# A change to a kernel

A Trainium2 kernel in raw Bass. Each change is traced through the code before it is run; then its result is given, and at the end why.

## The inputs

The reference program's inputs, by name, type and shape:

~~~text
x: float32 [50000, 128]
src: int32 [25000]
dst: int32 [25000]
edge_attr3_4x1: float32 [25000, 4, 1]
edge_attr_70: float32 [25000, 70]
L0_gnn_Wf: float32 [449, 128]
L0_gnn_bf: float32 [128]
L0_gnn_Wq: float32 [128, 128]
L0_gnn_Wk: float32 [128, 128]
L0_gnn_Wa: float32 [128, 1]
L0_gnn_Wu: float32 [128, 128]
L0_gnn_bu: float32 [128]
~~~

## The kernel

This version passes the check below. Parts that the changes do not touch are left out, as marked.

~~~python
from contextlib import ExitStack
import concourse.bass as bass
from concourse import mybir
F32 = mybir.dt.float32
F16 = mybir.dt.float16
I32 = mybir.dt.int32
ALU = mybir.AluOpType
ACT = mybir.ActivationFunctionType
N = 50000
E = 25000
D = 128
H = 4
HF = D // H
EF = 65
Q = 4
ST = Q * 128
NS = -(-E // ST)
NT = NS * Q
NP = NT * 128
HALF = NT // 2
TAIL = E - (NT - 1) * 128
ZP, ZR = 96, 11
ROWS = NS * ZP * ZR
ZK = 7
NZ = NS // ZK
assert NZ * ZK == NS
assert ROWS >= N + ST
AW = D + 4
XW = D + 1
EPS = 1e-5
C = 392
M = 128 * C
ZROW = M
UR = ZROW + 8
B = 8
NB = C // B
CH = C // 2
SN = 512
SHIFT = 15
BIAS = 256
EP, EC = 125, 200
PAD_CODE = (N + BIAS) << SHIFT
PAD = 2.0 ** ((PAD_CODE >> 23) - 127) * (1 + (PAD_CODE & 0x7FFFFF) / 2.0 ** 23)
HI = 98
HG = 4
NHG = 2 * EC // HG
HR = 8
CODES = 25
R = 6
NCH = (N // 128) // R
NMAIN = NCH * R * 128
NREST = N - NMAIN
FLIPS = {k: 2 if k == 9 else 1 for k in range(1, 17)}
EARLY = [(k, j) for k in range(1, 10) for j in range(k - 1, -1, -1)]
PER_STEP = 9
TURN0 = len(EARLY) // PER_STEP
TURNS = 14
HIST0 = TURN0 + TURNS - 1
GROUPS = 4
HISTN = NHG // GROUPS
NSUM = 10
AHEAD = 9
def sort_before(k):
    return 1 + sum(FLIPS[i] + 2 * i + (2 if i >= 10 else 0) for i in range(1, k))
def sort_at(k):
    return k * (k - 1) // 2 % 2
def turn_at(q):
    k = 10 + q // 2
    n = sort_before(k) + FLIPS[k]
    if q % 2 == 0:
        return k, sort_at(k), n
    return k, (sort_at(k) + 1 + k - 9) % 2, n + 1 + 2 * (k - 9)
def build(nc, x, src, dst, e_in, ea_in, Wf, bf, Wq, Wk, Wa, Wu, bu, out):
    key_rows = nc.dram_tensor("key_rows", (NP,), I32).ap()
    agg = nc.dram_tensor("agg", (ROWS, AW), F32).ap()
    x1 = nc.dram_tensor("x1", (N, XW), F32).ap()
    edge_d = nc.dram_tensor("edge_d", (E, 8), F32).ap()
    sorted_d = nc.dram_tensor("sorted_d", (128 * SN,), F32).ap()
    row_of = nc.dram_tensor("row_of", (HI * 512,), I32).ap()
    u = [nc.dram_tensor(f"u{i}", (UR, D), F32).ap() for i in range(3)]
    total = [nc.dram_tensor(f"total{i}", (UR, D), F32).ap() for i in range(3)]
    with ExitStack() as ctx:
        def sb(name, shape, dt=F32, stage=None):
            return (stage or ctx).enter_context(nc.sbuf_tensor(name, shape, dt))
        def sem(name):
            return ctx.enter_context(nc.semaphore(name))
        psum = ctx.enter_context(nc.psum_tensor("psum", [128, 4096], F32))
# ... lines 88 to 91 left out
        after = sb("after", [128, 128])
# ... lines 93 to 98 left out
        before = sb("before", [128, Q, ST])
# ... lines 100 to 104 left out
        cont = sb("cont", [128, C])
# ... lines 106 to 189 left out
        DECODE = HIST0 + 5
        PREFIX = HIST0 + 1 + HISTN
        with nc.Block() as block:
            @block.sync
            def _(sp):
# ... lines 195 to 217 left out
                for s in range(NS):
# ... lines 219 to 237 left out
                    sp.dma_start(key_row[par][:, :], key_rows[s * ST:(s + 1) * ST]
                                 .rearrange("(o n) -> o n", o=1).to_broadcast([128, ST])).then_inc(row_in[par], 16)
                    if s == 2:
                        sp.dma_start(wu[:, :], Wu[:, :]).then_inc(w_in, 16)
# ... lines 242 to 266 left out
            def _(g):
# ... lines 268 to 273 left out
                def scatter(s):
                    g.wait_ge(sc_done, s + 1)
                    g.wait_ge(r_copied, s + 1)
                    if s >= 1:
                        g.wait_ge(scat[(s - 1) % 2], ((s - 1) // 2 + 1) * 64)
                    else:
                        g.wait_ge(agg_zeroed, (NZ + 4) * 16)
                    for j in range(Q):
                        g.indirect_dma_start(agg[:, :], bass.IndirectOffsetOnAxis(
                            ap=sc_idx[:, s * Q + j:s * Q + j + 1], axis=0),
                            summed[s % NSUM][:, j, :], None, compute_op=ALU.add).then_inc(scat[s % 2], 16)
                g.wait_ge(key_set, 2)
                put_away = 0
# ... lines 287 to 308 left out
            def _(pe):
# ... lines 310 to 319 left out
                def add_up(s):
                    pe.wait_ge(same_set, s + 1)
                    pe.wait_ge(z_ready, s + 1)
                    if s >= 1:
                        pe.wait_ge(r_copied, s)
                    for b in range(Q):
                        for a in range(Q):
                            t = pe.matmul(r_bank[b // 2][:, b % 2 * AW:(b % 2 + 1) * AW],
                                          same[s % 2][:, a, b * 128:(b + 1) * 128], za[s % 2][:, a, :],
                                          start=(a == 0), stop=(a == Q - 1))
                    t.then_inc(r_done, 1)
                def turn(q):
                    k, a, n = turn_at(q)
                    pe.wait_ge(srt_set, n)
                    for i in range(4):
                        c = slice(i * 128, (i + 1) * 128)
                        t = pe.transpose(side[:, c], srt[a][:, c], ident[:, :])
                    t.then_inc(srt_turned, 1)
                def count(n):
                    pe.wait_ge(hi_set, n + 1)
                    pe.wait_ge(lo_set, (n + 1) * HG)
                    for i in range(HG):
                        t = pe.matmul(side[0:HI, :], hot_hi[n % HR][:, i, :], sign_lo[n % HR][:, i, :],
                                      start=(n == 0 and i == 0), stop=(n == NHG - 1 and i == HG - 1))
                    t.then_inc(counted, 1)
                for s in range(NS):
                    i = s % 3
                    pe.wait_ge(x_in[i], (s // 3 + 1) * 128)
                    pe.wait_ge(attr_in[i], s // 3 * 16 + (48 if s == NS - 1 else 16))
                    if s == 0:
                        pe.wait_ge(key_set, 1)
# ... lines 351 to 385 left out
            def _(act):
# ... lines 387 to 390 left out
                for s in range(NZ):
                    act.dma_start(agg[s * ZK * ZP * ZR:(s + 1) * ZK * ZP * ZR, :]
                                  .rearrange("(b p r) w -> p b (r w)", p=ZP, r=ZR),
                                  zero[:, :].unsqueeze(1).to_broadcast([ZP, ZK, ZR * AW])).then_inc(agg_zeroed, 16)
                for t in (*u, total[2]):
                    act.dma_start(t[ZROW:UR, :], zero[0:UR - ZROW, 0:D]).then_inc(agg_zeroed, 16)
                def copy_sums(s):
                    act.wait_ge(r_done, s + 1)
                    if s >= NSUM:
                        act.wait_ge(scat[s % 2], ((s - NSUM) // 2 + 1) * 64)
                    act.copy(summed[s % NSUM][:, 0:2, :], r_bank[0][:, 0:2 * AW].rearrange("p (j w) -> p j w", j=2)
                             ).then_inc(half_copied, 1)
                    act.wait_ge(half_copied, s + 1)
                    act.copy(summed[s % NSUM][:, 2:4, :], r_bank[1][:, 0:2 * AW].rearrange("p (j w) -> p j w", j=2)
                             ).then_inc(r_copied, 1)
                def signs(s, i0, i1):
                    if not HIST0 <= s < HIST0 + HISTN:
                        return
                    for i in range(i0, i1):
                        n = (s - HIST0) * GROUPS + i // HG
                        c = n * HG + i % HG
                        if i % HG == 0 and n >= HR:
                            act.wait_ge(counted, n - HR + 1)
                        act.activation(sign_lo[n % HR][:, i % HG, :], pos[0:EP, :], ACT.Sign, bias=lo_up[:, c:c + 1]
                                       ).then_inc(lo_set, 1)
# ... lines 416 to 437 left out
            def _(v):
# ... lines 439 to 449 left out
                v.tensor_copy(rows_f[:, :, :], rows_i[:, :, :, :].rearrange("r d h c -> r (d h) c")
                              ).then_inc(rows_f_set, 1)
                v.tensor_scalar(spare[:, :], part[:, :], float(N), None, ALU.add).then_inc(const_set, 1)
                v.tensor_scalar(after[:, :], pos[:, 0:128], part[:, 0:1], None, ALU.is_gt).then_inc(const_set, 1)
                v.wait_ge(key_t_done, 1)
# ... lines 455 to 461 left out
                v.tensor_scalar(wqk_t[:, 1, :], side[:, 128:256], wa[:, 0:1], float(D) ** -0.5,
                                ALU.mult, ALU.mult).then_inc(w_tc, 1)
                v.tensor_tensor(w_src[:, 0, :], w_raw[:, 0, :], w_raw[:, 2, :], ALU.add).then_inc(w_set, 1)
                v.tensor_tensor(w_dst[:, :], w_raw[:, 1, :], w_raw[:, 2, :], ALU.subtract).then_inc(w_set, 1)
                v.wait_ge(w_m, 1)
# ... lines 467 to 477 left out
                def codes():
# ... lines 479 to 494 left out
                    v.tensor_copy(hi_f[:, :], part_of[:, 0, :]).then_inc(code_set, 1)
                    v.tensor_scalar(lo_up[:, :], part_of[:, 1, :], -1.0, 0.5, ALU.mult, ALU.add).then_inc(code_set, 1)
                    v.tensor_scalar(ends_i[:, :, :], ends_f[:, :, :], float(BIAS), None, ALU.add).then_inc(code_set, 1)
                    v.wait_ge(code_set, 24)
                    v.tensor_scalar(ends_i[:, :, :], ends_i[:, :, :], SHIFT, None, ALU.logical_shift_left
                                    ).then_inc(code_set, 1)
                    v.tensor_tensor(edge_t[:, :, 0], ends_f[:, 0, :], ends_f[:, 1, :], ALU.add).then_inc(edge_set, 1)
                    v.wait_ge(iota_done, 3)
                    v.wait_ge(code_set, CODES)
                    v.tensor_tensor(srt_i[0:EP, 0:2 * EC].rearrange("p (d c) -> p d c", d=2), ends_i[:, :, :],
                                    id_i[0:EP, :, :], ALU.bitwise_or).then_inc(srt_set, 1)
                def compare(a, s, n):
                    v.wait_ge(srt_set, n)
                    lo, hi = (srt[a][:, :].rearrange("p (g t s) -> p g t s", t=2, s=s)[:, :, i, :] for i in range(2))
                    lo_out, hi_out = (srt[1 - a][:, :].rearrange("p (g t s) -> p g t s", t=2, s=s)[:, :, i, :]
                                      for i in range(2))
                    v.tensor_tensor(lo_out, lo, hi, ALU.min).then_inc(srt_set, 1)
                    v.tensor_tensor(hi_out, lo, hi, ALU.max).then_inc(srt_set, 1)
# ... lines 513 to 530 left out
                def sort_some(s):
                    if s < TURN0:
# ... lines 533 to 536 left out
                        if s == TURN0 - 1:
                            flip(10)
                        return
                    q = s - TURN0
                    k, a, n = turn_at(q)
                    v.wait_ge(srt_turned, q + 1)
                    v.tensor_copy(srt[1 - a][:, :], side[:, :]).then_inc(srt_set, 1)
                    bits = range(k - 10, -1, -1) if q % 2 == 0 else range(8, -1, -1)
                    for i, j in enumerate(bits):
                        compare((1 - a + i) % 2, 2 ** j, n + 1 + 2 * i)
                    if q % 2 == 1 and k < 16:
                        flip(k + 1)
                def high_parts(s):
                    for n in range((s - HIST0) * GROUPS, (s - HIST0 + 1) * GROUPS):
                        if n >= HR:
                            v.wait_ge(counted, n - HR + 1)
                        v.tensor_tensor(hot_hi[n % HR][:, :, :],
                                        pos[0:EP, 0:HI].unsqueeze(1).to_broadcast([EP, HG, HI]),
                                        hi_f[:, n * HG:(n + 1) * HG].unsqueeze(2).to_broadcast([EP, HG, HI]),
                                        ALU.is_equal).then_inc(hi_set, 1)
                def take_counts():
                    v.wait_ge(counted, NHG)
                    v.tensor_copy(balance[:, :], side[0:HI, :]).then_inc(cnt_set, 1)
                    v.wait_ge(cnt_set, 1)
                    v.tensor_scalar(cum[:, :], balance[:, :], balance[:, 511:512], 0.5, ALU.add, ALU.mult
                                    ).then_inc(cnt_set, 1)
                    v.wait_ge(cnt_set, 2)
                    v.tensor_copy(cnt[:, 0:1], cum[:, 0:1]).then_inc(cnt_set, 1)
                    v.tensor_tensor(cnt[:, 1:512], cum[:, 1:512], cum[:, 0:511], ALU.subtract).then_inc(cnt_set, 1)
                def rows_of_nodes():
                    v.wait_ge(base_done, 1)
                    v.tensor_copy(base_sb[:, :], side[0:HI, 0:1]).then_inc(cnt_set, 1)
                    v.wait_ge(cnt_set, 5)
                    v.tensor_scalar(end_row[:, :], cum[:, :], base_sb[:, 0:1], -1.0, ALU.add, ALU.add
                                    ).then_inc(cnt_set, 1)
                    v.tensor_scalar(empty[:, :], cnt[:, :], 0.0, None, ALU.is_equal).then_inc(cnt_set, 1)
                    v.wait_ge(cnt_set, 7)
                    v.tensor_scalar(to_zero[:, :], end_row[:, :], -1.0, float(ZROW), ALU.mult, ALU.add
                                    ).then_inc(cnt_set, 1)
                    v.wait_ge(cnt_set, 8)
                    v.tensor_tensor(to_zero[:, :], to_zero[:, :], empty[:, :], ALU.mult).then_inc(cnt_set, 1)
                    v.wait_ge(cnt_set, 9)
                    v.tensor_tensor(row_i[:, :], end_row[:, :], to_zero[:, :], ALU.add).then_inc(row_set, 1)
                def decode():
                    v.wait_ge(code_in, 16)
# ... lines 582 to 584 left out
                    v.wait_ge(code_set, CODES + 1)
                    v.tensor_scalar(keyf[:, :], code[:, :], -float(BIAS), None, ALU.add).then_inc(dec_set, 1)
                    v.wait_ge(dec_set, 2)
                    v.tensor_scalar(key0[:, :], ones[:, 0:128], keyf[:, 0:1], None, ALU.mult).then_inc(dec_set, 1)
                    v.memset(cont[:, 0:1], 0.0)
                    v.tensor_tensor(cont[:, 1:C], keyf[:, 1:C], keyf[:, 0:C - 1], ALU.is_equal)
                    v.scalar_tensor_tensor(in_first[:, :], keyf[:, :], keyf[:, 0:1], ones[:, 0:C], ALU.is_equal, ALU.mult,
                                           accum_out=first_n[:, :]).then_inc(dec_set, 1)
                    v.wait_ge(dec_set, 4)
                    v.tensor_scalar(first_n[:, :], first_n[:, :], -1.0, None, ALU.add).then_inc(dec_set, 1)
                    v.wait_ge(dec_set, 5)
                    v.tensor_scalar(is_end[:, :], pos[:, 0:C], first_n[:, 0:1], None, ALU.is_equal)
                    v.scalar_tensor_tensor(first_idx[:, :], part[:, 0:1], float(C), first_n[:, :], ALU.mult, ALU.add)
                    v.wait_ge(e_in_sem, 16)
                    v.tensor_copy(edge_t[:, :, 1:1 + H], e_raw[:, :, :]).then_inc(edge_set, 1)
                def chains():
                    v.wait_ge(key0_done, 1)
                    v.scalar_tensor_tensor(chain[:, :], side[:, 128:256], keyf[:, C - 1:C], after[:, :],
                                           ALU.is_equal, ALU.mult).then_inc(dec_set, 1)
                for s in range(NS):
                    i, par = s % 3, s % 2
                    tile = slice(s * Q, (s + 1) * Q)
                    v.wait_ge(attr_in[i], s // 3 * 16 + (48 if s == NS - 1 else 16))
                    v.tensor_scalar(mask[:, :], attr[i][:, :, 0], 8.0, None, ALU.is_lt).then_inc(mask_set, 1)
                    v.wait_ge(row_in[par], s // 2 * 16 + 16)
# ... lines 610 to 636 left out
                    v.wait_ge(ex_set, s + 1)
                    v.scalar_tensor_tensor(act_f[:, :], b_h[:, :], 0.0, ex[:, :], ALU.max, ALU.add
                                           ).then_inc(act_set, 1)
                    v.wait_ge(act_set, s * (Q + 1) + 1)
                    v.wait_ge(mask_set, s + 1)
                    for j in range(Q):
                        c = slice(j * 128, (j + 1) * 128)
                        v.tensor_scalar(act_f[:, c], act_f[:, c], -1.0, mask[:, j:j + 1], ALU.add, ALU.mult
                                        ).then_inc(act_set, 1)
                    v.wait_ge(act_set, s * (Q + 1) + Q + 1)
                    v.wait_ge(n_earlier, s + 1)
                    for j in range(Q):
                        c = slice(j * 128, (j + 1) * 128)
                        v.tensor_tensor_reduce(junk[:, 0, c], b_t[:, c], act_f[:, c], 1.0, 0.0, ALU.mult, ALU.add,
                                               logit[:, j:j + 1]).then_inc(logit_set, 1)
                    v.scalar_tensor_tensor(sc_tmp[:, tile], key[:, tile], -1.0, spare[:, :], ALU.mult, ALU.add
                                           ).then_inc(sc_set, 1)
                    v.wait_ge(sc_set, s * 2 + 1)
                    v.scalar_tensor_tensor(sc_tmp[:, tile], earlier[:, tile], 0.0, sc_tmp[:, tile], ALU.is_gt, ALU.mult
                                           ).then_inc(sc_set, 1)
                    v.wait_ge(sc_set, s * 2 + 2)
                    v.tensor_tensor(sc_idx[:, tile], sc_tmp[:, tile], key[:, tile], ALU.add).then_inc(sc_done, 1)
                    v.wait_ge(exp_set, s + 1)
                    v.tensor_copy(za[par][:, :, D], att[:, :]).then_inc(att_put, 1)
                    v.wait_ge(att_put, s + 1)
                    v.tensor_tensor(za[par][:, :, 0:D], act_f[:, :].rearrange("p (j f) -> p j f", j=Q),
                                    exp_att[:, :].unsqueeze(2).to_broadcast([128, Q, D]), ALU.mult
                                    ).then_inc(z_ready, 1)
        held.close()
        far_i = sb("far_i", [128, C], I32)
        far_row = sb("far_row", [128, C], I32)
        wt = psum[:, 1024:1024 + C * H].rearrange("p (c h) -> p c h", h=H)
        inv_even = psum[:, 1024 + C * H:1024 + C * H + C * H // 2].rearrange("p (c h) -> p c h", h=H)
        inv_odd = sb("inv_odd", [128, C // 2, H])
        carry = bank[1][:, 0:D]
        inv_first = sb("inv_first", [128, H])
# ... lines 673 to 691 left out
        shift = [sb(f"shift{i}", [128, R], F32, held) for i in range(4)]
        def shape(s):
            return (NREST, 1) if s == NCH else (128, R)
        def chunk(a, s, w):
            if s == NCH:
                return a[NMAIN:N, 0:w].rearrange("(p r) f -> p r f", r=1)
            v = a[0:NMAIN, 0:w].rearrange("(p c r) f -> p c r f", p=128, r=R)[:, s, :, :]
            return v
        def norm_sems(tag):
            return (*(sem(tag + n) for n in ("res_set", "stat_set", "mv_set", "log_set", "rstd_set", "shift_set",
                                             "normed_set")), [sem(f"{tag}written{i}") for i in range(2)])
        def moments(v, s, sems):
            P, RR = shape(s)
            res_set, stat_set, mv_set, log_set, rstd_set, shift_set, normed_set, written = sems
            v.wait_ge(res_set, s + 1)
            for r in range(RR):
                t = v.bn_stats(stats[0:P, r, :], res[s % 4][0:P, r, :])
            t.then_inc(stat_set, 1)
            v.wait_ge(stat_set, s + 1)
            for r in range(RR):
                t = v.bn_aggr(mv[s % 4][0:P, r, :], stats[0:P, r, :])
            t.then_inc(mv_set, 1)
        def root(act, s, sems):
            P, RR = shape(s)
            res_set, stat_set, mv_set, log_set, rstd_set, shift_set, normed_set, written = sems
            act.wait_ge(mv_set, s + 1)
            act.activation(log_v[s % 2][0:P, 0:RR], mv[s % 4][0:P, 0:RR, 1], ACT.Ln, bias=eps_t[0:P, 0:1]
                           ).then_inc(log_set, 1)
            act.wait_ge(log_set, s + 1)
            act.activation(rstd[s % 4][0:P, 0:RR], log_v[s % 2][0:P, 0:RR], ACT.Exp, scale=-0.5).then_inc(rstd_set, 1)
        def shifts(v, s, sems):
            P, RR = shape(s)
            res_set, stat_set, mv_set, log_set, rstd_set, shift_set, normed_set, written = sems
            v.wait_ge(rstd_set, s + 1)
            v.scalar_tensor_tensor(shift[s % 4][0:P, 0:RR], mv[s % 4][0:P, 0:RR, 0], -1.0, rstd[s % 4][0:P, 0:RR],
                                   ALU.mult, ALU.mult).then_inc(shift_set, 1)
        def scale(act, s, sems, rows=None):
            P, RR = shape(s)
# ... lines 730 to 733 left out
            for r in range(RR):
                t = act.activation(normed[s % 2][0:P, r, 0:D], res[s % 4][0:P, r, :], ACT.Identity,
                                   bias=shift[s % 4][0:P, r:r + 1], scale=rstd[s % 4][0:P, r:r + 1])
            if rows is None:
                t.then_inc(normed_set, 1)
            else:
                at = fin_rest[:, :] if s == NCH else rows[:, s * R:s * R + R]
                act.copy(normed[s % 2][0:P, 0:RR, D].bitcast(I32), at).then_inc(normed_set, 1)
        def put(sp, s, sems, to, w=D):
            P, RR = shape(s)
            res_set, stat_set, mv_set, log_set, rstd_set, shift_set, normed_set, written = sems
            sp.wait_ge(normed_set, s + 1)
            sp.dma_start(chunk(to, s, w), normed[s % 2][0:P, 0:RR, 0:w]).then_inc(written[s % 2], 16)
        def xcv(slot, P, RR, w):
            return xc[slot][0:P, 0:RR * w].rearrange("p (r f) -> p r f", r=RR)
        chunk_in = [sem(f"n_chunk_in{i}") for i in range(4)]
        xa_t_set, decay_set, xa_set, xa_turned, node_mm = (sem("n_" + n) for n in (
            "xa_t_set", "decay_set", "xa_set", "xa_turned", "node_mm"))
        edge_in = [sem(f"n_edge_in{i}") for i in range(2)]
        far_set, far_i_set = sem("n_far_set"), sem("n_far_i_set")
        wt_set, last_done = sem("n_wt_set"), sem("n_last_done")
        n_sems = norm_sems("n_")
        n_res, n_normed, n_written = n_sems[0], n_sems[6], n_sems[7]
        def halves(s):
            return 1 if s == NCH else 2
        def node_sync(sp):
            for s in range(NCH + 1):
                P, RR = shape(s)
                if s >= 4:
                    sp.wait_ge(n_res, s - 3)
                sp.dma_start(xcv(s % 4, P, RR, D), chunk(x, s, D)).then_inc(chunk_in[s % 4], 16)
                sp.dma_start(ag[s % 4][0:P, 0:RR, :], chunk(agg, s, AW)).then_inc(chunk_in[s % 4], 16)
                if s >= 4:
                    put(sp, s - 4, n_sems, x1, XW)
            for s in range(NCH - 3, NCH + 1):
                put(sp, s, n_sems, x1, XW)
        def node_gpsimd(g):
            for c in range(C):
                g.indirect_dma_start(edge_s[:, c, :], None, edge_d[:, :], bass.IndirectOffsetOnAxis(
                    ap=edge_id[:, c:c + 1], axis=0)).then_inc(edge_in[c // CH], 16)
            for i in range(2):
                g.wait_ge(n_written[i], (NCH + 2 - i) // 2 * 16)
        def node_scalar(act):
            act.preload_act_table_set("natural_log_exp_and_others")
            for s in range(NCH + 4):
                if s <= NCH:
                    P, RR = shape(s)
# ... lines 781 to 795 left out
        def node_tensor(pe):
            for s in range(NCH + 1):
                P, RR = shape(s)
# ... lines 799 to 811 left out
                for r in range(RR):
                    o = bank[b + 2 + r // 4][0:P, r % 4 * 128:r % 4 * 128 + 128]
                    t = pe.matmul(o, xa_t[:, r * 128:r * 128 + P], wu[:, :], start=False,
                                  stop=(r % 4 == 3 or r == RR - 1))
                t.then_inc(node_mm, 1)
            pe.wait_ge(wt_set, 9)
            pe.matmul(bank[0][:, 0:H], chain[:, :], e_last[:, :], start=True, stop=True).then_inc(last_done, 1)
        def node_vector(v):
            def make_xa(s):
                P, RR = shape(s)
                v.wait_ge(decay_set, s + 1)
                if s >= 1:
                    v.wait_ge(xa_turned, s)
                for r in range(RR):
                    t = v.scalar_tensor_tensor(xa[0:P, r, :], ag[s % 4][0:P, r, 0:D],
                                               decay[0:P, s % 4, r:r + 1], xcv(s % 4, P, RR, D)[:, r, :],
                                               ALU.mult, ALU.add)
                t.then_inc(xa_set, 1)
            def make_res(s):
                P, RR = shape(s)
# ... lines 832 to 835 left out
                for h in range(halves(s)):
                    c = min(RR - 4 * h, 4)
                    t = v.tensor_tensor(res[s % 4][0:P, 4 * h:4 * h + c, :],
                                        xcv(s % 4, P, RR, D)[:, 4 * h:4 * h + c, :],
                                        bank[b + 2 + h][0:P, 0:c * 128].rearrange("p (r f) -> p r f", f=128),
                                        ALU.add)
                t.then_inc(n_res, 1)
                moments(v, s, n_sems)
# ... lines 844 to 850 left out
            for i in range(2):
                cs = slice(i * CH, (i + 1) * CH)
                v.wait_ge(edge_in[i], CH * 16)
                v.tensor_tensor(far[:, cs], edge_s[:, cs, 0], keyf[:, cs], ALU.subtract).then_inc(far_set, 1)
                v.wait_ge(far_set, i + 1)
                v.tensor_scalar(far_i[:, cs], far[:, cs], 0.0, None, ALU.max).then_inc(far_i_set, 1)
            v.memset(cross_sum[:, :], 0.0)
            v.tensor_tensor(differ[:, :], far[:, :], keyf[:, :], ALU.not_equal).then_inc(wt_set, 1)
            for h in range(H):
                v.tensor_tensor_scan(e_sum[:, h, :], cont[:, :], edge_s[:, :, 1 + h], 0.0, ALU.mult, ALU.add
                                     ).then_inc(wt_set, 1)
            v.wait_ge(wt_set, 5)
            for h in range(H):
                v.tensor_copy(e_last[:, h:h + 1], e_sum[:, h, C - 1:C]).then_inc(wt_set, 1)
            v.wait_ge(n_res, NCH + 1)
            v.tensor_tensor(wt, edge_s[:, :, 1:1 + H], differ[:, :].unsqueeze(2).to_broadcast([128, C, H]),
                            ALU.mult).then_inc(wt_set, 1)
            v.wait_ge(last_done, 1)
            v.tensor_copy(e_carry[:, :], bank[0][:, 0:H]).then_inc(wt_set, 1)
            v.wait_ge(wt_set, 11)
            for h in range(H):
                v.scalar_tensor_tensor(e_sum[:, h, :], in_first[:, :], e_carry[:, h:h + 1], e_sum[:, h, :],
                                       ALU.mult, ALU.add).then_inc(wt_set, 1)
            v.wait_ge(wt_set, 15)
            v.scalar_tensor_tensor(e_sum[:, :, :], e_sum[:, :, :], 0.0, e_sum[:, :, :],
                                   ALU.is_equal, ALU.add).then_inc(wt_set, 1)
            v.wait_ge(wt_set, 16)
            v.reciprocal(e_sum[:, :, :], e_sum[:, :, :]).then_inc(wt_set, 1)
            v.wait_ge(wt_set, 17)
            by_parity = e_sum[:, :, :].rearrange("p h (c t) -> p c h t", t=2)
            v.tensor_copy(inv_even, by_parity[:, :, :, 0])
            v.tensor_copy(inv_odd[:, :, :], by_parity[:, :, :, 1])
            for h in range(H):
                v.tensor_tensor_reduce(junk[:, h, 0:C], e_sum[:, h, :], is_end[:, :], 1.0, 0.0, ALU.mult, ALU.add,
                                       inv_first[:, h:h + 1]).then_inc(wt_set, 1)
            v.wait_ge(wt_set, 21)
        gx = [sb(f"gx{i}", [128, B * XW], F32, held) for i in range(4)]
        z_even = [sb(f"z_even{i}", [128, B // 2, D], F32, held) for i in range(2)]
        z_odd = [bank[i].rearrange("p (j f) -> p j f", f=D) for i in range(2)]
        shared = bank[7].rearrange("p (j f) -> p j f", f=D)
        last_z = sb("last_z", [128, D], F32, held)
        us = [sb(f"us{i}", [128, B, D], F32, held) for i in range(3)]
        tp = [sb(f"tp{i}", [128, B, D], F32, held) for i in range(3)]
        tn = [sb(f"tn{i}", [128, B, D], F32, held) for i in range(3)]
        cross = sb("cross", [128, D], F32, held)
        g_in = [sem(f"h_g_in{i}") for i in range(4)]
        t_in = [sem(f"h_t_in{i}") for i in range(3)]
        u_out = [sem(f"h_u_out{i}") for i in range(3)]
        t_out = [sem(f"h_t_out{i}") for i in range(3)]
        (z_set, run_set, us_set, shared_set, tn_set, row_kept, last_kept, carried, x_set, x_out) = (
            sem("h_" + n) for n in ("z_set", "run_set", "us_set", "shared_set", "tn_set", "row_kept",
                                    "last_kept", "carried", "x_set", "x_out"))
        def hop(h):
            source = x1 if h == 0 else u[h - 1]
            idx = far_i if h == 0 else far_row
            width = XW if h == 0 else D
            share = (1.0, 0.5, 1.0 / 6, 1.0 / 24)[h]
            so_far = (None, u[0], total[0], total[1])[h]
            target = total[h - 1] if h else None
            done = h * NB
            run0 = h * (C - 1)
            t0 = (h - 1) * NB
            def slot(b, m, n):
                return n * ((NB - 1 - b % m) // m + 1) + b // m
            def rows(t, b):
                return t[0:M, :].rearrange("(p c) f -> p c f", c=C)[:, b * B:(b + 1) * B, :]
            def outs(i, n):
                return slot(i, 3, n + 1) * 16
            def by_head(t):
                return t.rearrange("p j (h f) -> p j h f", h=H)
            def per_head(w):
                return w.unsqueeze(3).to_broadcast([128, B // 2, H, HF])
            def half(t, i):
                return t.rearrange("p (j t) f -> p j t f", t=2)[:, :, i, :]
            def gxv(i):
                return gx[i][:, 0:B * width].rearrange("p (j f) -> p j f", j=B)
            def hop_sync(sp):
                if h == 1:
                    sp.wait_ge(x_out, 16)
                elif h:
                    for i in range(3):
                        sp.wait_ge(t_out[i], outs(i, h - 2))
                for b in range(NB + 1):
                    if h and b < NB:
                        if h > 1 or b >= 3:
                            sp.wait_ge(tn_set, (t0 + b - 2) * 2)
                        sp.dma_start(tp[b % 3][:, :, :], rows(so_far, b)).then_inc(t_in[b % 3], 16)
                    if b >= 1:
                        k = b - 1
                        if h < 3:
                            sp.wait_ge(us_set, (done + k + 1) * 2)
                            sp.dma_start(rows(u[h], k), us[k % 3][:, :, :]).then_inc(u_out[k % 3], 16)
                        if h:
                            sp.wait_ge(tn_set, (t0 + k + 1) * 2)
                            sp.dma_start(rows(target, k), tn[k % 3][:, :, :]).then_inc(t_out[k % 3], 16)
            def hop_gpsimd(g):
                if h == 1:
                    g.wait_ge(row_kept, NB)
                for b in range(NB):
                    if b >= 4:
                        g.wait_ge(z_set, (done + b - 3) * 2)
                        if h == 0:
                            g.wait_ge(row_kept, b - 3)
                    for j in range(B):
                        c = b * B + j
                        if h == 0 and c % CH == 0:
                            g.wait_ge(far_i_set, c // CH + 1)
                        g.indirect_dma_start(gx[b % 4][:, j * width:(j + 1) * width], None, source[:, :],
                                             bass.IndirectOffsetOnAxis(ap=idx[:, c:c + 1], axis=0)
                                             ).then_inc(g_in[b % 4], 16)
                for i in range(3):
                    if h < 3:
                        g.wait_ge(u_out[i], outs(i, h))
                    else:
                        g.wait_ge(t_out[i], outs(i, 2))
                table = u[h] if h < 3 else target
                g.wait_ge(x_set, 2 * h + 1)
                g.indirect_dma_start(table[0:M, :], bass.IndirectOffsetOnAxis(ap=first_idx[:, 0:1], axis=0),
                                     (cross if h < 3 else cross_sum)[:, :], None, compute_op=ALU.add).then_inc(x_out, 16)
                g.wait_ge(x_out, h * 16 + 16)
            def hop_tensor(pe):
                pe.wait_ge(last_kept, h + 1)
                pe.matmul(carry, chain[:, :], last_z[:, :], start=True, stop=True).then_inc(carried, 1)
            def hop_scalar(act):
                if h:
                    for b in range(NB):
                        for i in range(2):
                            n = (done + b) * 2 + i
                            act.wait_ge(us_set, n + 1)
                            if b or i:
                                act.wait_ge(tn_set, (t0 + b) * 2 + i)
                            act.mul(shared, half(us[b % 3][:, :, :], i), share).then_inc(shared_set, 1)
                else:
                    for b in range(NB):
                        act.wait_ge(g_in[b % 4], (slot(b, 4, h) + 1) * B * 16)
                        act.copy(far_row[:, b * B:(b + 1) * B], gxv(b % 4)[:, :, D].bitcast(I32)
                                 ).then_inc(row_kept, 1)
            def hop_vector(v):
                def add_total(b, i):
                    if i == 0:
                        v.wait_ge(t_in[b % 3], slot(b, 3, h - 1) * 16 + 16)
                        if h > 1 or b >= 3:
                            v.wait_ge(t_out[b % 3], slot(b, 3, h - 1) * 16)
                    v.wait_ge(shared_set, (t0 + b) * 2 + i + 1)
                    v.tensor_tensor(half(tn[b % 3][:, :, :], i), shared, half(tp[b % 3][:, :, :], i), ALU.add
                                    ).then_inc(tn_set, 1)
                for b in range(NB):
                    z = (z_even[b % 2][:, :, :], z_odd[b % 2])
                    was = z_odd[1 - b % 2]
                    v.wait_ge(g_in[b % 4], (slot(b, 4, h) + 1) * B * 16)
                    w = wt[:, b * B:(b + 1) * B, :]
                    for i in range(2):
                        v.tensor_tensor(by_head(z[i]), by_head(half(gxv(b % 4)[:, :, 0:D], i)),
                                        per_head(half(w, i)), ALU.mult).then_inc(z_set, 1)
                    if h and b >= 1:
                        add_total(b - 1, 0)
                    v.wait_ge(z_set, (done + b + 1) * 2)
                    for j in range(B):
                        c = b * B + j
                        if c == 0:
                            continue
                        prev = z[(j - 1) % 2][:, (j - 1) // 2, :] if j else was[:, B // 2 - 1, :]
                        here = z[j % 2][:, j // 2, :]
                        if c >= 2:
                            v.wait_ge(run_set, run0 + c - 1)
                        v.scalar_tensor_tensor(here, prev, cont[:, c:c + 1], here, ALU.mult, ALU.add
                                               ).then_inc(run_set, 1)
                        if h and b >= 1 and j == 3:
                            add_total(b - 1, 1)
                    v.wait_ge(run_set, run0 + b * B + B - 1)
                    if b == NB - 1:
                        v.tensor_copy(last_z[:, :], z[1][:, B // 2 - 1, :]).then_inc(last_kept, 1)
                    if h < 3 and b >= 3:
                        v.wait_ge(u_out[b % 3], slot(b, 3, h) * 16)
                    if h and b >= 3:
                        v.wait_ge(shared_set, (t0 + b - 2) * 2)
                    cs = slice(b * B // 2, (b + 1) * B // 2)
                    for i, r in enumerate((inv_even[:, cs, :], inv_odd[:, cs, :])):
                        v.tensor_tensor(by_head(half(us[b % 3][:, :, :], i)), by_head(z[i]), per_head(r), ALU.mult
                                        ).then_inc(us_set, 1)
                if h:
                    add_total(NB - 1, 0)
                    add_total(NB - 1, 1)
                v.wait_ge(carried, h + 1)
                v.tensor_tensor(cross[:, :].rearrange("p (h f) -> p h f", h=H),
                                carry.rearrange("p (h f) -> p h f", h=H),
                                inv_first[:, :].unsqueeze(2).to_broadcast([128, H, HF]), ALU.mult
                                ).then_inc(x_set, 1)
                if h:
                    v.wait_ge(x_set, 2 * h)
                    v.scalar_tensor_tensor(cross_sum[:, :], cross[:, :], share, cross_sum[:, :], ALU.mult, ALU.add
                                           ).then_inc(x_set, 1)
            return hop_sync, hop_gpsimd, hop_tensor, hop_scalar, hop_vector
        hops = [hop(h) for h in range(4)]
        o_in = [sem(f"o_in{i}") for i in range(4)]
        o_row = [sem(f"o_row{i}") for i in range(4)]
        o_sems = norm_sems("o_")
        o_res, o_normed, o_written = o_sems[0], o_sems[6], o_sems[7]
        with nc.Block() as block:
            @block.sync
            def _(sp):
                node_sync(sp)
                for hop_of in hops:
                    hop_of[0](sp)
                for s in range(NCH + 1):
                    P, RR = shape(s)
                    if s >= 4:
                        sp.wait_ge(o_res, s - 3)
                    sp.dma_start(xcv(s % 4, P, RR, XW), chunk(x1, s, XW)).then_inc(o_in[s % 4], 16)
                    if s >= 4:
                        put(sp, s - 4, o_sems, out)
                for s in range(NCH - 3, NCH + 1):
                    put(sp, s, o_sems, out)
                for i in range(2):
                    sp.wait_ge(o_written[i], (NCH + 2 - i) // 2 * 16)
            @block.gpsimd
            def _(g):
                node_gpsimd(g)
                for hop_of in hops:
                    hop_of[1](g)
                for s in range(NCH + 1):
                    P, RR = shape(s)
                    if s >= 4:
                        g.wait_ge(o_res, s - 3)
                    for r in range(RR):
                        at = fin_rest[:, :] if s == NCH else fin_idx[:, s * R + r:s * R + r + 1]
                        g.indirect_dma_start(ag[s % 4][0:P, r, 0:D], None, total[2][:, :],
                                             bass.IndirectOffsetOnAxis(ap=at, axis=0)).then_inc(o_row[s % 4], 16)
            @block.scalar
            def _(act):
                node_scalar(act)
                for hop_of in hops:
                    hop_of[3](act)
                for s in range(NCH + 2):
                    if s <= NCH:
                        root(act, s, o_sems)
                    if s >= 1:
                        scale(act, s - 1, o_sems)
            @block.vector
            def _(v):
# ... lines 1091 to 1093 left out
                for s in range(NCH + 2):
                    if s <= NCH:
                        P, RR = shape(s)
# ... lines 1097 to 1100 left out
                        v.scalar_tensor_tensor(res[s % 4][0:P, 0:RR, :], xcv(s % 4, P, RR, XW)[:, :, 0:D], 2.0,
                                               ag[s % 4][0:P, 0:RR, 0:D], ALU.mult, ALU.add).then_inc(o_res, 1)
                        moments(v, s, o_sems)
                    if s >= 1:
                        shifts(v, s - 1, o_sems)
            @block.tensor
            def _(pe):
                node_tensor(pe)
                for hop_of in hops:
                    hop_of[2](pe)
_INS = ['x', 'src', 'dst', 'edge_attr3_4x1', 'edge_attr_70', 'L0_gnn_Wf', 'L0_gnn_bf', 'L0_gnn_Wq', 'L0_gnn_Wk',
        'L0_gnn_Wa', 'L0_gnn_Wu', 'L0_gnn_bu']
def kernel(**inputs):
# ... lines 1114 to 1119 left out
    for name in _INS:
        a = _np.ascontiguousarray(inputs[name])
        arrays[f"in_{name}_dram"] = a
        args.append(nc.dram_tensor(f"in_{name}_dram", a.shape, _mybir.dt.from_np(a.dtype), kind="ExternalInput").ap())
    args.append(nc.dram_tensor("out_0_dram", (N, D), _mybir.dt.float32, kind="ExternalOutput").ap())
    build(nc, *args)
    r = _run(nc, [arrays], core_ids=[0])
    return r.results[0]["out_0_dram"]
~~~

## The check

Each version is built for the chip and then run in the instruction-level simulator with its race detector on. The run must end, and the outputs must be finite and agree with the reference within bounds. A version can fail by a data race, a semaphore race, a deadlock, NaN or inf, wrong values, a read of memory that it has not written, or a refusal by the build. The simulator fills memory that was never written with NaN and refuses most reads of bytes that still belong to an earlier tile.

## Change 1, to the kernel above

~~~diff
--- before.py
+++ after.py
@@ -897,6 +897,8 @@
         t_in = [sem(f"h_t_in{i}") for i in range(3)]
         u_out = [sem(f"h_u_out{i}") for i in range(3)]
         t_out = [sem(f"h_t_out{i}") for i in range(3)]
+        (g_part, z_part, us_part, tn_part, u_part_out, t_part_out) = (
+            sem("h_" + n) for n in ("g_part", "z_part", "us_part", "tn_part", "u_part_out", "t_part_out"))
         (z_set, run_set, us_set, shared_set, tn_set, row_kept, last_kept, carried, x_set, x_out) = (
             sem("h_" + n) for n in ("z_set", "run_set", "us_set", "shared_set", "tn_set", "row_kept",
                                     "last_kept", "carried", "x_set", "x_out"))
@@ -919,9 +921,12 @@
             def by_head(t):
                 return t.rearrange("p j (h f) -> p j h f", h=H)
             def per_head(w):
-                return w.unsqueeze(3).to_broadcast([128, B // 2, H, HF])
+                return w.unsqueeze(3).to_broadcast([128, w.shape[1], H, HF])
             def half(t, i):
                 return t.rearrange("p (j t) f -> p j t f", t=2)[:, :, i, :]
+            def landed(b):
+                n = (slot(b, 4, h) + 1) * B * 16
+                return n - (h + (b == NB - 1)) * B // 2 * 16 if b % 4 == (NB - 1) % 4 else n
             def gxv(i):
                 return gx[i][:, 0:B * width].rearrange("p (j f) -> p j f", j=B)
             def hop_sync(sp):
@@ -930,6 +935,7 @@
                 elif h:
                     for i in range(3):
                         sp.wait_ge(t_out[i], outs(i, h - 2))
+                    sp.wait_ge(t_part_out, (h - 1) * 16)
                 for b in range(NB + 1):
                     if h and b < NB:
                         if h > 1 or b >= 3:
@@ -937,12 +943,23 @@
                         sp.dma_start(tp[b % 3][:, :, :], rows(so_far, b)).then_inc(t_in[b % 3], 16)
                     if b >= 1:
                         k = b - 1
+                        cs = slice(0, B)
+                        if k == NB - 1:
+                            cs = slice(B // 2, B)
+                            if h < 3:
+                                sp.wait_ge(us_part, (h + 1) * 2)
+                                sp.dma_start(rows(u[h], k)[:, 0:B // 2, :], us[k % 3][:, 0:B // 2, :]
+                                             ).then_inc(u_part_out, 16)
+                            if h:
+                                sp.wait_ge(tn_part, h)
+                                sp.dma_start(rows(target, k)[:, 0:B // 2, :], tn[k % 3][:, 0:B // 2, :]
+                                             ).then_inc(t_part_out, 16)
                         if h < 3:
                             sp.wait_ge(us_set, (done + k + 1) * 2)
-                            sp.dma_start(rows(u[h], k), us[k % 3][:, :, :]).then_inc(u_out[k % 3], 16)
+                            sp.dma_start(rows(u[h], k)[:, cs, :], us[k % 3][:, cs, :]).then_inc(u_out[k % 3], 16)
                         if h:
                             sp.wait_ge(tn_set, (t0 + k + 1) * 2)
-                            sp.dma_start(rows(target, k), tn[k % 3][:, :, :]).then_inc(t_out[k % 3], 16)
+                            sp.dma_start(rows(target, k)[:, cs, :], tn[k % 3][:, cs, :]).then_inc(t_out[k % 3], 16)
             def hop_gpsimd(g):
                 if h == 1:
                     g.wait_ge(row_kept, NB)
@@ -957,12 +974,16 @@
                             g.wait_ge(far_i_set, c // CH + 1)
                         g.indirect_dma_start(gx[b % 4][:, j * width:(j + 1) * width], None, source[:, :],
                                              bass.IndirectOffsetOnAxis(ap=idx[:, c:c + 1], axis=0)
-                                             ).then_inc(g_in[b % 4], 16)
+                                             ).then_inc(g_part if C - B <= c < C - B // 2 else g_in[b % 4], 16)
                 for i in range(3):
                     if h < 3:
                         g.wait_ge(u_out[i], outs(i, h))
                     else:
                         g.wait_ge(t_out[i], outs(i, 2))
+                if h < 3:
+                    g.wait_ge(u_part_out, h * 16 + 16)
+                else:
+                    g.wait_ge(t_part_out, h * 16)
                 table = u[h] if h < 3 else target
                 g.wait_ge(x_set, 2 * h + 1)
                 g.indirect_dma_start(table[0:M, :], bass.IndirectOffsetOnAxis(ap=first_idx[:, 0:1], axis=0),
@@ -973,7 +994,7 @@
                 pe.matmul(carry, chain[:, :], last_z[:, :], start=True, stop=True).then_inc(carried, 1)
             def hop_scalar(act):
                 if h:
-                    for b in range(NB):
+                    for b in range(NB - 1):
                         for i in range(2):
                             n = (done + b) * 2 + i
                             act.wait_ge(us_set, n + 1)
@@ -982,55 +1003,97 @@
                             act.mul(shared, half(us[b % 3][:, :, :], i), share).then_inc(shared_set, 1)
                 else:
                     for b in range(NB):
-                        act.wait_ge(g_in[b % 4], (slot(b, 4, h) + 1) * B * 16)
+                        act.wait_ge(g_in[b % 4], landed(b))
+                        if b == NB - 1:
+                            act.wait_ge(g_part, B // 2 * 16)
                         act.copy(far_row[:, b * B:(b + 1) * B], gxv(b % 4)[:, :, D].bitcast(I32)
                                  ).then_inc(row_kept, 1)
             def hop_vector(v):
+                def room_for_total(b):
+                    v.wait_ge(t_in[b % 3], slot(b, 3, h - 1) * 16 + 16)
+                    if h > 1 or b >= 3:
+                        v.wait_ge(t_out[b % 3], slot(b, 3, h - 1) * 16)
                 def add_total(b, i):
                     if i == 0:
-                        v.wait_ge(t_in[b % 3], slot(b, 3, h - 1) * 16 + 16)
-                        if h > 1 or b >= 3:
-                            v.wait_ge(t_out[b % 3], slot(b, 3, h - 1) * 16)
-                    v.wait_ge(shared_set, (t0 + b) * 2 + i + 1)
+                        room_for_total(b)
+                    v.wait_ge(shared_set, ((h - 1) * (NB - 1) + b) * 2 + i + 1)
                     v.tensor_tensor(half(tn[b % 3][:, :, :], i), shared, half(tp[b % 3][:, :, :], i), ALU.add
                                     ).then_inc(tn_set, 1)
-                for b in range(NB):
-                    z = (z_even[b % 2][:, :, :], z_odd[b % 2])
-                    was = z_odd[1 - b % 2]
-                    v.wait_ge(g_in[b % 4], (slot(b, 4, h) + 1) * B * 16)
-                    w = wt[:, b * B:(b + 1) * B, :]
+                def weigh(b, c0, c1, i):
+                    return v.tensor_tensor(by_head(half_of(b, i)[:, c0 // 2:c1 // 2, :]),
+                                           by_head(half(gxv(b % 4)[:, c0:c1, 0:D], i)),
+                                           per_head(half(wt[:, b * B + c0:b * B + c1, :], i)), ALU.mult)
+                def divide(b, c0, c1, i):
+                    r = (inv_even, inv_odd)[i][:, (b * B + c0) // 2:(b * B + c1) // 2, :]
+                    return v.tensor_tensor(by_head(half(us[b % 3][:, c0:c1, :], i)),
+                                           by_head(half_of(b, i)[:, c0 // 2:c1 // 2, :]), per_head(r), ALU.mult)
+                def half_of(b, i):
+                    return z_odd[b % 2] if i else z_even[b % 2][:, :, :]
+                def column(b, j):
+                    return half_of(b, j % 2)[:, j // 2, :]
+                def run_on(b, j):
+                    c = b * B + j
+                    if c == 0:
+                        return
+                    if c >= 2:
+                        v.wait_ge(run_set, run0 + c - 1)
+                    prev = column(b, j - 1) if j else column(b - 1, B - 1)
+                    v.scalar_tensor_tensor(column(b, j), prev, cont[:, c:c + 1], column(b, j), ALU.mult, ALU.add
+                                           ).then_inc(run_set, 1)
+                for b in range(NB - 1):
+                    v.wait_ge(g_in[b % 4], landed(b))
                     for i in range(2):
-                        v.tensor_tensor(by_head(z[i]), by_head(half(gxv(b % 4)[:, :, 0:D], i)),
-                                        per_head(half(w, i)), ALU.mult).then_inc(z_set, 1)
+                        weigh(b, 0, B, i).then_inc(z_set, 1)
                     if h and b >= 1:
                         add_total(b - 1, 0)
                     v.wait_ge(z_set, (done + b + 1) * 2)
                     for j in range(B):
-                        c = b * B + j
-                        if c == 0:
-                            continue
-                        prev = z[(j - 1) % 2][:, (j - 1) // 2, :] if j else was[:, B // 2 - 1, :]
-                        here = z[j % 2][:, j // 2, :]
-                        if c >= 2:
-                            v.wait_ge(run_set, run0 + c - 1)
-                        v.scalar_tensor_tensor(here, prev, cont[:, c:c + 1], here, ALU.mult, ALU.add
-                                               ).then_inc(run_set, 1)
+                        run_on(b, j)
                         if h and b >= 1 and j == 3:
                             add_total(b - 1, 1)
                     v.wait_ge(run_set, run0 + b * B + B - 1)
-                    if b == NB - 1:
-                        v.tensor_copy(last_z[:, :], z[1][:, B // 2 - 1, :]).then_inc(last_kept, 1)
                     if h < 3 and b >= 3:
                         v.wait_ge(u_out[b % 3], slot(b, 3, h) * 16)
                     if h and b >= 3:
-                        v.wait_ge(shared_set, (t0 + b - 2) * 2)
-                    cs = slice(b * B // 2, (b + 1) * B // 2)
-                    for i, r in enumerate((inv_even[:, cs, :], inv_odd[:, cs, :])):
-                        v.tensor_tensor(by_head(half(us[b % 3][:, :, :], i)), by_head(z[i]), per_head(r), ALU.mult
-                                        ).then_inc(us_set, 1)
+                        v.wait_ge(shared_set, ((h - 1) * (NB - 1) + b - 2) * 2)
+                    for i in range(2):
+                        divide(b, 0, B, i).then_inc(us_set, 1)
+                b, m = NB - 1, B // 2
+                v.wait_ge(g_part, (h + 1) * m * 16)
+                for i in range(2):
+                    weigh(b, 0, m, i).then_inc(z_part, 1)
                 if h:
-                    add_total(NB - 1, 0)
-                    add_total(NB - 1, 1)
+                    add_total(b - 1, 0)
+                    add_total(b - 1, 1)
+                    room_for_total(b)
+                v.wait_ge(z_part, (h + 1) * 2)
+                for j in range(m):
+                    run_on(b, j)
+                v.wait_ge(run_set, run0 + b * B + m - 1)
+                if h < 3:
+                    v.wait_ge(u_out[b % 3], slot(b, 3, h) * 16)
+                if h:
+                    v.wait_ge(shared_set, ((h - 1) * (NB - 1) + b - 2) * 2)
+                for i in range(2):
+                    divide(b, 0, m, i).then_inc(us_part, 1)
+                if h:
+                    v.wait_ge(us_part, (h + 1) * 2)
+                    v.scalar_tensor_tensor(tn[b % 3][:, 0:m, :], us[b % 3][:, 0:m, :], share, tp[b % 3][:, 0:m, :],
+                                           ALU.mult, ALU.add).then_inc(tn_part, 1)
+                v.wait_ge(g_in[b % 4], landed(b))
+                for i in range(2):
+                    weigh(b, m, B, i).then_inc(z_set, 1)
+                v.wait_ge(z_set, (done + b + 1) * 2)
+                for j in range(m, B):
+                    run_on(b, j)
+                v.wait_ge(run_set, run0 + C - 1)
+                v.tensor_copy(last_z[:, :], column(b, B - 1)).then_inc(last_kept, 1)
+                for i in range(2):
+                    divide(b, m, B, i).then_inc(us_set, 1)
+                if h:
+                    v.wait_ge(us_set, (done + b + 1) * 2)
+                    v.scalar_tensor_tensor(tn[b % 3][:, m:B, :], us[b % 3][:, m:B, :], share, tp[b % 3][:, m:B, :],
+                                           ALU.mult, ALU.add).then_inc(tn_set, 2)
                 v.wait_ge(carried, h + 1)
                 v.tensor_tensor(cross[:, :].rearrange("p (h f) -> p h f", h=H),
                                 carry.rearrange("p (h f) -> p h f", h=H),
~~~

### Trace

1. Hunks in order:
   - six semaphores are added: `g_part`, `z_part`, `us_part`, `tn_part`, `u_part_out`, `t_part_out`;
   - `per_head` takes its width from `w.shape[1]`, and `landed(b)` replaces the `g_in` count;
   - `hop_sync` gets a `t_part_out` wait and splits the stores of block 48 into columns 0:4 and 4:8;
   - `hop_gpsimd` sends four gathers per hop to `g_part` and waits on the part stores;
   - `hop_scalar` stops at block 47, and its h=0 branch uses `landed` plus `g_part`;
   - `hop_vector` gets helpers, a loop over 48 blocks and a split block 48 whose totals are added on the vector engine.

2. Gather counts. NB=49, B=8, m=4, and 48%4=0, so `g_in[0]` serves blocks 0, 4, ..., 48, which is 13 per hop. `C - B <= c < C - B // 2` takes c=384..387 to `g_part`. One hop therefore adds 12·128+64 = 1600 to `g_in[0]`, against the old 1664. `landed(0)` at h=1 is 14·128−64 = 1728 = 1600+128. `landed(48)` at h=0 is 1664−64 = 1600, and at h=3 it is 52·128−4·64 = 6400 = 4·1600. `g_part` reaches 64(h+1), the value waited for. The counts agree.

3. Could gathers of block 48 fill the wait for block 44? They sit behind `z_set, (done + b - 3) * 2`, which for b=48 is (done+45)·2, reached after block 44 was weighed. At h=0 `row_kept` ≥ 45 also covers the scalar engine's read. The same waits protect `gx[0]` from being overwritten early.

4. Partial reads of `gx[0]`. The first `weigh` reads columns 0:4 while gathers may still write 4:8. The slice is `gxv(b % 4)[:, c0:c1, 0:D]`, so the ranges are disjoint even as bounding ranges. The second `weigh` waits for `landed(48)`. The scalar engine's `far_row` copy of all eight columns waits for both semaphores.

5. Shapes and operands. `half(...)` over four columns gives [128,2,128], `by_head` gives [128,2,4,32], and `per_head` gives [128,2,4,32]. `divide` indexes (384+4)//2 = 194..196 in the inverse arrays, inside 196. The Trainium skill's PSUM page allows a VectorE instruction one PSUM tensor input. `weigh` reads `gx` in SBUF and `wt` in PSUM. `divide` reads `z_even` with PSUM `inv_even`, or PSUM `z_odd` with SBUF `inv_odd`. `run_on` always pairs one even and one odd column. Each has one PSUM input.

6. Running sum. `run_set` gains 391 per hop. After j=0..3 of block 48 the last c is 387, and the wait is run0+384+3 = run0+387. Column 388 waits run0+387, and the last wait is run0+391. Column 384 reads `column(47, 7)`, already final by its wait run0+383. The first half's data is covered by `z_part` ≥ 2(h+1), the second's by `z_set` ≥ (done+49)·2, with 96+2 increments per hop.

7. `us[0]` in block 48. The old store is k=45: `slot(48,3,h)` = 17h+16, and `u_out[0]` still gains 17·16 per hop. The scalar engine's old read is block 45: `((h - 1) * 48 + 46) * 2` is met after both muls of block 45. The part store reads columns 0:4 after `us_part`, while `divide(b, m, B, i)` writes 4:8, which is disjoint. At the next hop block 0 writes all of `us[0]`: its `g_in` wait follows gathers issued after `x_out`, and that scatter followed `u_out` and `u_part_out`. This closes.

8. Totals through `shared`. The scalar engine now gives 96 increments per hop, and `add_total` expects `((h - 1) * (NB - 1) + b) * 2 + i + 1`. At h=2, b=0, i=0 that is 97, correct. `tn_set` still gains 98: 96 plus `then_inc(tn_set, 2)`. The first mul of the next hop waits `us_set` done·2+1, which the vector engine raises after its last read of `shared`. Bank 7 (columns 3584 on) stays clear of `inv_even`, which ends at 3376.

9. Is an increment of 2 on a compute instruction refused? The Trainium skill's quick reference says compute semaphores increment by 1, set against 16 for DMAs. Whether a builder check rejects 2 is not shown. No waiter needs the intermediate value 98h−1 after the last add, since the scalar engine stops at block 47 and `sp` waits for the full 98h. In count it is right; the doubt about its legality remains a small risk.

10. `tn[0]` across hops. At h=2, `add_total(0, 0)` writes all even columns of `tn[0]`, and the earlier part store reads 0:4. The vector engine waits only `t_out[0]` ≥ 17·16, so is the part store unordered? It also waits `t_in[0]`, whose load `sp` issues after `sp.wait_ge(t_part_out, (h - 1) * 16)`. The order is carried through that load, so the suspicion falls. The new load into `tp[0]` follows `sp`'s own waits on `tn_part` and on the previous hop's full `tn_set`, hence follows both reads.

11. Block 48 of `tn[0]`. `room_for_total(48)` needs `t_in[0]` for load 48 and the store of block 45. Both fused adds follow waits on `us_part` and `us_set`, so their reads of `us[0]` see finished writes. `us*share + tp` equals the former two steps.

12. Deadlock check. `sp` loads `tp` 48 after `tn_set` (t0+46)·2, reached when block 46 runs `add_total(45, 1)`. The scalar engine's last mul needs `add_total(47, 0)`, which precedes `add_total(47, 1)` on the vector queue. `sp` stores k=47 after that, then `us_part`, `tn_part`, `us_set`, `tn_set`, the order in which the vector engine raises them. Nothing waits backwards.

13. DRAM order. The scatter into `u[h]` waits 17(h+1)·16 on each of the first counters (16 per hop for the other two residues) and `u_part_out` 16(h+1). At h=3 it waits `t_part_out` 48. Hop 1 reads `u[0]` after `x_out`; hops 2 and 3 read totals after both store counters.

14. PE. `carry` is bank 1. Between `last_kept` and its wait for `carried` the vector engine touches bank 0, the `inv_even` banks and SBUF only; its last bank 1 access before that, column 384, is older. No collision.

15. Forecast. No new buffer is allocated; six semaphores is small growth, though the total is partly hidden. The riskiest access is the rewrite of `tn[0]` at the start of a hop, closed by `sp.wait_ge(t_part_out, (h - 1) * 16)` before the `tp` load. The increment of 2 is the remaining doubt. A pass is expected.

Verdict before the run: it passes the check (chance of passing: 88 in 100).

### Result

The version passed the check. It also gave the right result on a Trainium2 chip.

## Why change 1 passed

A near version failed with a semaphore race:

~~~text
SemaphoreRace: DVE (I-24293) waits for semaphore $189 h_g_in0 >= 1600, which can be met by Pool (I-13328) (incremented it to 1552), Pool (I-13331) (incremented it to 1568), Pool (I-13334) (incremented it to 1584), Pool (I-13337) (incremented it to 1600) and also by Pool (I-13340) (incremented it to 1616), Pool (I-13343) (incremented it to 1632), Pool (I-13346) (incremented it to 1648), Pool (I-13349) (incremented it to 1664): on hardware the wait may pass after either.
~~~

From that version to this one (the hunks that bear on the fault; 4 others are left out):

~~~diff
--- before.py
+++ after.py
@@ -925,4 +925,7 @@
             def half(t, i):
                 return t.rearrange("p (j t) f -> p j t f", t=2)[:, :, i, :]
+            def landed(b):
+                n = (slot(b, 4, h) + 1) * B * 16
+                return n - (h + (b == NB - 1)) * B // 2 * 16 if b % 4 == (NB - 1) % 4 else n
             def gxv(i):
                 return gx[i][:, 0:B * width].rearrange("p (j f) -> p j f", j=B)
@@ -972,5 +975,5 @@
                         g.indirect_dma_start(gx[b % 4][:, j * width:(j + 1) * width], None, source[:, :],
                                              bass.IndirectOffsetOnAxis(ap=idx[:, c:c + 1], axis=0)
-                                             ).then_inc(g_in[b % 4], 16)
+                                             ).then_inc(g_part if C - B <= c < C - B // 2 else g_in[b % 4], 16)
                 for i in range(3):
                     if h < 3:
@@ -1055,5 +1060,5 @@
                         divide(b, 0, B, i).then_inc(us_set, 1)
                 b, m = NB - 1, B // 2
-                v.wait_ge(g_in[b % 4], slot(b, 4, h) * B * 16 + m * 16)
+                v.wait_ge(g_part, (h + 1) * m * 16)
                 for i in range(2):
                     weigh(b, 0, m, i).then_inc(z_part, 1)
~~~

The easiest place to break is the first half of block 48. `weigh(b, 0, m, i)` reads columns 0 to 3 of `gx[0]` while the gathers of columns 4 to 7 may still be in flight. Those four gathers therefore need a semaphore that the other four, which are ordered neither after them nor after the wait, do not raise.

`.then_inc(g_part if C - B <= c < C - B // 2 else g_in[b % 4], 16)` provides it. Only c = 384 to 387 raise `g_part`, by 64 a hop, so `v.wait_ge(g_part, (h + 1) * m * 16)` needs all four. `landed` takes those 64 out of `g_in[0]`: 1600 a hop.

The near version sent all eight gathers to `g_in[0]` and waited for `slot(b, 4, h) * B * 16 + m * 16`, which at h = 0 is 1536 + 64 = 1600. The message names that wait. The four gathers I-13328 to I-13337 can meet it, and so can I-13340 to I-13349, which carry the count to 1664. Any mix of completions adding up to 64 passes it, even one in which a column of the first half is still missing.

The rule comes from the message and from the Trainium skill's DMA page: the writes of DMAs in flight together are not ordered, and one that shares a semaphore can have its count filled by another. On a chip the near version is not run.

The trace in hindsight. The forecast was right. Steps 2 and 4 decide the case: c = 384 to 387 go to `g_part`, which reaches 64(h+1), while `g_in[0]` gains 12·128 + 64 = 1600 a hop. They recount correctly, but neither says why a part count on the shared `g_in[0]` would be ambiguous; step 3 asks it only for block 44. Step 15 puts the largest risk on `tn[0]` instead, whose order through `t_part_out` also recounts. Step 9 left open whether `then_inc(tn_set, 2)` is legal; the pass shows that the build accepts it and the chip run gave the right result. That doubt rested on unknown builder behaviour.

To carry over. When a batch of DMAs counted on one semaphore is split so that a consumer starts after some of them, check that the early part has a semaphore of its own, or that the rest is ordered after the early part or after the wait for it, and that every later threshold on the old one drops by the increments moved away.
